# A change to a kernel

A Trainium2 kernel in raw Bass. Each change is traced through the code before it is run; then its result is given, and at the end why.

## The inputs

The reference program's inputs, by name, type and shape:

~~~text
x: float32 [1, 48, 128, 128]
L0_conv_qkv_w: float32 [144, 48]
L0_conv_dw_w: float32 [144, 1, 3, 3]
L0_conv_proj_w: float32 [48, 48]
L0_conv_temperature: float32 [1, 1, 1]
L1_conv_w_in: float32 [288, 48]
L1_conv_w_dw: float32 [288, 1, 3, 3]
L1_conv_fft_mask: float32 [288, 1, 1, 8, 5]
L1_conv_w_out: float32 [48, 144]
L2_conv_A_log: float32 [192, 192]
L2_conv_D_param: float32 [192]
L2_conv_W_B: float32 [192, 192]
L2_conv_b_B: float32 [192]
L2_conv_W_C: float32 [192, 192]
L2_conv_b_C: float32 [192]
L2_conv_W_dt: float32 [192, 192]
L2_conv_b_dt: float32 [192]
L3_conv_w1_off: float32 [48, 48, 3, 3]
L3_conv_b1_off: float32 [48]
L3_conv_w2_off: float32 [4, 48, 1, 1]
L3_conv_b2_off: float32 [4]
L3_conv_w1_mod: float32 [48, 48, 3, 3]
L3_conv_b1_mod: float32 [48]
L3_conv_w2_mod: float32 [48, 48, 1, 1]
L3_conv_b2_mod: float32 [48]
~~~

## The kernel

This version passes the check below. Parts that the changes do not touch are left out, as marked.

~~~python
import numpy as np
from contextlib import ExitStack
import concourse.bass as bass
from concourse import mybir
F32 = mybir.dt.float32
BF16 = mybir.dt.bfloat16
F16 = mybir.dt.float16
I32 = mybir.dt.int32
U32 = mybir.dt.uint32
ALU = mybir.AluOpType
ACT = mybir.ActivationFunctionType
AX = mybir.AxisListType
ds = bass.ds
# ... lines 14 to 21 left out
BLK = 512
P = 128
# ... lines 24 to 26 left out
    def sb(self, name, shape, dt=F32):
        return self.ctx.enter_context(self.nc.sbuf_tensor(f"{self.tag}_{name}", shape, dt))
# ... lines 29 to 121 left out
def wait_past(eng, sem, value):
    if not isinstance(value, int) or value > 0:
        eng.wait_ge(sem, value)
# ... lines 125 to 130 left out
        rows = x_split[0:SPAN, ds((row0 + dy) * W, 4 * W)].rearrange("c (r w) -> c r w", w=W)
        o0, o1 = max(0, -dx), W - max(0, dx)
        for half in range(2):
# ... lines 134 to 145 left out
QUADS = KQUARTER // KT
UNITS = 2 * QUADS
# ... lines 148 to 165 left out
        ln = Names(nc, layer, "a")
# ... lines 167 to 194 left out
        scale = n.sb("scale", [P, 2 * C + 8])
# ... lines 196 to 199 left out
        loaded, proj_loaded, cleared, padded, prepared = (n.sem(s) for s in (
            "loaded", "proj_loaded", "cleared", "padded", "prepared"))
# ... lines 202 to 356 left out
    for k, (half, dy, dx, source) in enumerate(steps):
# ... lines 358 to 363 left out
def project_qkv(nc, image, norm, out_w, halves, values, x_split, x_pair, qk_split, v_split, ones, most):
    with ExitStack() as ctx:
# ... lines 366 to 369 left out
        unit = n.sb("unit", [SPAN, BLK])
# ... lines 371 to 378 left out
        cleared, x_high, lowered_dve, lowered_act, x_low = (n.sem(s) for s in (
            "cleared", "x_high", "lowered_dve", "lowered_act", "x_low"))
        qk_conv, v_conv, squared, norms, rooted, inverse, unit_ready, hi_ready, lo_ready = (n.sem(s) for s in (
            "qk_conv", "v_conv", "squared", "norms", "rooted", "inverse", "unit_ready", "hi_ready", "lo_ready"))
# ... lines 383 to 514 left out
        def _(act):
            def split_high(k):
                nc.scalar.activation(x_split[LO, QUARTERS[k]], image[HI, QUARTERS[k]], ACT.Identity, bias=shift,
                                     scale=rstd).then_inc(x_high, 1)
            def lower(k):
                nc.scalar.activation(image[LO, QUARTERS[k]], image[HI, QUARTERS[k]], ACT.Identity, bias=shift,
                                     scale=rstd).then_inc(lowered_act, 1)
# ... lines 522 to 550 left out
def attend(nc, image, halves, values, out_scale, bound, temp, stats):
    with ExitStack() as ctx:
# ... lines 553 to 565 left out
        sums = n.ps("sums", [P, 2, BLK])
# ... lines 567 to 628 left out
        def _(pe):
            def score(n):
                b, g, slot = n // QUADS, n % QUADS, n // QUADS % 2
                if g == 0:
                    pe.wait_ge(q_loaded[slot], 128 * (b // 2 + 1))
# ... lines 634 to 645 left out
            def weigh_high(u):
                b, g, slot = u // UNITS, u % UNITS, u // UNITS % 2
# ... lines 648 to 655 left out
            def weigh_low(u):
                g, slot = u % UNITS, u // UNITS % 2
# ... lines 658 to 671 left out
        def _(act):
# ... lines 673 to 679 left out
            for u in range(ALL_UNITS):
                act.wait_ge(scores_ready, u + 1)
                wait_past(act, used, u + 1 - RING)
                nc.scalar.activation(prob[:, u % RING, :], scores[:, u % SLOTS_S, :], ACT.Exp, bias=bound[:, 0:1],
                                     scale=temp[:, 0:1]).then_inc(prob_ready, 1)
# ... lines 685 to 688 left out
        def _(dve):
            def low(u):
# ... lines 691 to 734 left out
PATCH = 8
HALF = PATCH // 2
# ... lines 737 to 740 left out
SLAB = PATCH + 2
# ... lines 742 to 750 left out
def patch_filter_layer(nc, image, gmean, norm, sems, ident, d, stats, kept_image, kept):
    with ExitStack() as ctx:
# ... lines 753 to 776 left out
        loaded, masks_loaded, dwa_loaded, cleared, made = (n.sem(s) for s in (
            "loaded", "masks_loaded", "dwa_loaded", "cleared", "made"))
        staged, turned, turned_copied, spectrum, spectrum_copied, mixed, masked, inverted, placed, halo = (
            n.sem(s) for s in ("staged", "turned", "turned_copied", "spectrum", "spectrum_copied", "mixed", "masked",
# ... lines 781 to 785 left out
        def load_masks(sp):
            for dst, src in ((mask[0:64, :], d["mask"]), (mask[64:P, :], d["mask"]), (mask2[0:64, :], d["mask_mirror"]),
                             (mask2[64:P, :], d["mask_mirror"])):
                sp.dma_start(dst, src).then_inc(masks_loaded, 16)
# ... lines 790 to 804 left out
        def make_diagonals(act):
            act.wait_ge(dwa_loaded, 16)
            for t in range(TAPS):
                nc.scalar.activation(diag[:, t, :], ident[:, :], ACT.Copy, scale=dwa[:, t:t + 1]).then_inc(made, 1)
# ... lines 809 to 836 left out
        def _(pe):
            def depthwise(k, ph, taps):
                for t in taps:
# ... lines 840 to 843 left out
                    for out, row0, nrow in ((ps_d, 0, HALF), (ps_m, HALF, PE_ROWS - HALF)):
                        src = slab_a[:, ph, t // 3 + row0:t // 3 + row0 + nrow, t % 3:t % 3 + W]
# ... lines 846 to 858 left out
            def transform(r, hf, ph, conv, out):
# ... lines 860 to 878 left out
                for t in range(4):
                    wait_past(pe, masked, q * 4 + max(0, t - 1))
                    nc.tensor.matmul(ps_y[:, t % 2, 0:MIX], spec[:, t, :], w_in[:, :], start=True,
                                     stop=True).then_inc(mixed, 1)
                for b, c0 in ((0, 0), (1, P)):
                    use = hf * 3 + b
                    wait_past(pe, placed, q * 3 + b - 1)
                    for t in range(4):
                        if b == 0:
                            pe.wait_ge(masked, q * 4 + t + 1)
# ... lines 889 to 921 left out
        def _(act):
            def stage(r, hf):
                q = r * 2 + hf
                wait_past(act, turned, q)
                src = image[HI, ds(r * (PATCH * W) + W, PATCH * W)].rearrange(
                    "c (y p x) -> c p y x", y=PATCH, x=PATCH)[:, 8 * hf:8 * hf + 8]
                dst = staged_x.rearrange("c (p y x) -> c p y x", y=PATCH, x=PATCH)
                nc.scalar.activation(dst, src, ACT.Identity, bias=norm[HI, 1:2], scale=norm[HI, 0:1]).then_inc(staged, 1)
# ... lines 930 to 940 left out
            def place(r, hf, ph, b):
# ... lines 942 to 945 left out
                if b < 2:
                    slab = (slab_a, slab_b)[b]
                    dst = slab[:, ph, 2:SLAB, columns].rearrange("c y (p x) -> c y p x", x=PATCH)
                    src = ps_i[:, use % 2, :].rearrange("c (p y x) -> c y p x", y=PATCH, x=PATCH)
                else:
                    dst = slab_c[:, ph, 2:HALF + 2, columns].rearrange("c y (p x) -> c y p x", x=PATCH)
                    src = ps_i[0:SPAN, use % 2, 0:BLK // 2].rearrange("c (p y x) -> c y p x", y=HALF, x=PATCH)
                nc.scalar.copy(dst, src).then_inc(placed, 1)
# ... lines 954 to 1023 left out
        def _(dve):
            def tap(sem, acc, slab, w, k, t, ph, row0, nrow):
                if t > 0:
                    dve.wait_ge(sem, k * TAPS + t)
                src = slab[:, ph, row0 + t // 3:row0 + t // 3 + nrow, t % 3:t % 3 + W]
                out = acc[:, ph, 0:nrow, :]
                if t == 0:
                    ins = nc.vector.tensor_scalar(out, src, w[:, t:t + 1], None, ALU.mult)
                else:
                    ins = nc.vector.scalar_tensor_tensor(out=out, in0=src, scalar=w[:, t:t + 1], in1=out,
                                                         op0=ALU.mult, op1=ALU.add)
                ins.then_inc(sem, 1)
# ... lines 1036 to 1067 left out
            def count(j):
                dve.wait_ge(added, j + 2)
                nc.vector.bn_stats(stats[HI, ds(j, 1), :].rearrange("c a b -> c (a b)"),
                                   image[HI, ds(j * BLK + W, BLK)]).then_inc(counted, 1)
            def mix(r, hf):
                q = r * 2 + hf
                for t in range(4):
# ... lines 1075 to 1077 left out
                    nc.vector.tensor_tensor(ym[:, t, :], ps_y[:, t % 2, 0:MIX], mask[:, :], ALU.mult).then_inc(masked, 1)
# ... lines 1079 to 1129 left out
D = C * WIN * WIN
D1 = D - P
NT = H // WIN
L = NT * NT
HALF_D = D // 2
GD = 6
NG = D // GD
CH = 1024
# ... lines 1138 to 1145 stand in the diff
SIGMOID_1 = float(1.0 / (1.0 + np.exp(-1.0)))
def scan_layer(nc, image, gmean, norm, sems, ident, d, stats, kept_image, kept):
    parts = nc.dram_tensor("parts", [D, 2, 3, L], BF16, kind="Internal").ap()
    y_rows = nc.dram_tensor("y_rows", [D, L], F32, kind="Internal").ap()
# ... lines 1150 to 1156 stand in the diff
    return y_rows, skip_rows, kept_image, returned
def project_tokens(nc, image, gmean, norm, sems, d, b_c, parts, skip_rows, kept, stats):
    with ExitStack() as ctx:
        n = Names(nc, ctx, "t")
        w_bc = n.sb("w_bc", [SPAN, WIN, 4, P])
        w_dt = n.sb("w_dt", [SPAN, WIN, D])
        w_u = n.sb("w_u", [SPAN, WIN, D])
        bias_bc = n.sb("bias_bc", [P, 4])
# ... lines 1165 to 1169 left out
        first = n.sb("first", [HALF_D, 2, BLK])
# ... lines 1171 to 1173 left out
        both = n.sb("both", [HALF_D, 2, BLK])
        rest = n.sb("rest", [HALF_D, 2, 2, BLK])
        part = n.sb("part", [HALF_D, 2, 3, 2, BLK], BF16)
        names = ("loaded", "cleared", "paired_dve", "paired_act", "dt_ready", "u_ready", "bc_ready", "bc_copied",
                 "absolute", "exponential", "logarithm", "softened", "positive", "softplus", "delta_u", "skipped",
                 "split", "low_split", "skip_stored", "part_stored0", "part_stored1")
        (loaded, cleared, paired_dve, paired_act, dt_ready, u_ready, bc_ready, bc_copied,
         absolute, exponential, logarithm, softened, positive, softplus, delta_u, skipped,
         split, low_split, skip_stored, part_stored0, part_stored1) = (n.sem(s) for s in names)
        part_stored = [part_stored0, part_stored1]
        nblk = L // BLK
        nload = 9
        def load_weights(sp):
            for dst, src in ((bias_bc[:, :], d["b_bc"]), (bias_dt[:, :], d["b_dt"]), (skip_w[:, :], d["skip"])):
                sp.dma_start(dst, src).then_inc(loaded, 16)
            sp.wait_ge(cleared, 3)
            for dst, src in ((w_bc, d["w_bc"]), (w_dt, d["w_dt"]), (w_u, d["w_pick"])):
                for rows, places in ((LO, slice(0, WIN)), (HI, slice(WIN, 2 * WIN))):
                    sp.dma_start(dst[rows], src[:, places]).then_inc(loaded, 16)
            sp.wait_ge(kept, 16 * 2 * NPR)
            sp.wait_ge(loaded, 16 * nload)
# ... lines 1195 to 1203 stand in the diff
            pool.wait_ge(cleared, 7)
        group_norm(nc, "gn2", image, gmean, norm, sems, False, beside_sync=load_weights, beside_pool=clear,
                   stats_ready=stats)
        ps_b = n.ps("ps_b", [P, 4, BLK])
        ps_dt = n.ps("ps_dt", [HALF_D, 2, BLK])
        ps_u = n.ps("ps_u", [HALF_D, 2, BLK])
        block = ctx.enter_context(nc.Block())
# ... lines 1211 to 1214 left out
        def _(sp):
            def tokens(i):
                for half in range(2):
                    rows = slice(half * HALF_D, (half + 1) * HALF_D)
                    sp.wait_ge(skipped, i * 2 + half + 1)
                    sp.nop(nofuse=True)
                    sp.dma_start(skip_rows[rows, ds(i * BLK, BLK)], skip[:, :]).then_inc(skip_stored, 16)
                    for k in range(3):
                        if k < 2:
                            sp.wait_ge(split, i * 6 + half * 3 + (1, 3)[k])
# ... lines 1225 to 1227 left out
                        sp.dma_start(parts[rows, :, k, ds(i * BLK, BLK)], part[:, half, k, :, :]).then_inc(
# ... lines 1229 to 1235 left out
        def _(pool):
            def low_parts(i):
                for half in range(2):
                    nlow = i * 4 + half * 2
                    pool.wait_ge(split, i * 6 + half * 3 + 3)
# ... lines 1241 to 1248 left out
        def _(pe):
            def project(out, w, i):
                for b in range(WIN):
                    rows = image[0:SPAN, ds(i * (16 * W) + W, 16 * W)].rearrange(
# ... lines 1253 to 1256 left out
            def deltas(i, first=False):
                for half in range(2):
# ... lines 1259 to 1261 left out
                    f = slice(half * HALF_D, (half + 1) * HALF_D)
                    project(ps_dt[:, half, :], lambda b: w_dt[:, b, f], i).then_inc(dt_ready, 1)
            def inputs(i, first=False):
                for half in range(2):
                    if not first:
                        pe.wait_ge(skipped, (i - 1) * 2 + half + 1)
                    pe.nop(nofuse=True)
                    f = slice(half * HALF_D, (half + 1) * HALF_D)
                    project(ps_u[:, half, :], lambda b: w_u[:, b, f], i).then_inc(u_ready, 1)
# ... lines 1271 to 1277 stand in the diff
            pe.wait_ge(paired_act, 1)
            deltas(0, True)
            stats(0, True)
            pe.wait_ge(paired_dve, 5)
            pe.wait_ge(paired_act, 3)
            deltas(1)
            inputs(0, True)
# ... lines 1285 to 1291 left out
        def _(act):
            def first_absolute(i):
                act.wait_ge(dt_ready, i * 2 + 2)
                wait_past(act, softened, i * 2)
                for half in range(2):
                    nc.scalar.activation(first[:, half, :], ps_dt[:, half, :], ACT.Abs,
                                         bias=bias_dt[:, half:half + 1]).then_inc(absolute, 1)
            def second_absolute(j):
                act.wait_ge(softened, j * 2 + 2)
                wait_past(act, softplus, j * 2)
                for half in range(2):
                    nc.scalar.activation(second[:, half, :], once[:, half, :], ACT.Abs,
                                         bias=bias_two[:, half:half + 1]).then_inc(absolute, 1)
            def exponentials(i, levels):
                for level, t in levels:
                    act.wait_ge(absolute, i * 4 + level * 2 + 2)
                    nc.scalar.activation(t[:, :, :], t[:, :, :], ACT.Exp, scale=-1.0).then_inc(exponential, 1)
            def logarithms(i, levels):
                for level, t in levels:
                    act.wait_ge(exponential, i * 2 + level + 1)
                    nc.scalar.activation(t[:, :, :], t[:, :, :], ACT.Ln, bias=1.0).then_inc(logarithm, 1)
            def copy_stats(i, ks):
# ... lines 1314 to 1326 stand in the diff
                first_absolute(i)
                exponentials(i, levels)
                copy_stats(i, (0, 1))
                logarithms(i, levels)
                copy_stats(i, (2, 3))
            act.sem_inc(absolute, 2)
            act.sem_inc(exponential, 1)
            act.sem_inc(logarithm, 1)
            for k in (0, 2, 3):
                nc.scalar.activation(rows_of(HI, k, 1), rows_of(HI, k, 1), ACT.Identity, bias=norm[HI, 1:2],
                                     scale=norm[HI, 0:1]).then_inc(paired_act, 1)
# ... lines 1338 to 1349 left out
        def _(dve):
# ... lines 1351 to 1363 left out
            def finish(j):
                for half in range(2):
# ... lines 1366 to 1369 left out
                    wait_past(dve, split, nsplit)
# ... lines 1371 to 1376 left out
                    nc.vector.tensor_scalar(skip[:, :], ps_u[:, half, :], skip_w[:, half:half + 1], SIGMOID_1,
# ... lines 1378 to 1380 left out
                    nc.vector.tensor_copy(part[:, half, 0, :, :], both[:, :, :]).then_inc(split, 1)
                    dve.wait_ge(split, nsplit + 1)
                    wait_past(dve, low_split, j * 4 + half * 2 - 2)
                    nc.vector.tensor_tensor(rest[:, half, :, :], both[:, :, :], part[:, half, 0, :, :],
                                            ALU.subtract).then_inc(split, 1)
                    dve.wait_ge(split, nsplit + 2)
                    nc.vector.tensor_copy(part[:, half, 1, :, :], rest[:, half, :, :]).then_inc(split, 1)
# ... lines 1388 to 1391 left out
            for k, part_k, a in ((1, LO, 0), (1, HI, 1), (2, LO, 0), (3, LO, 0)):
                pair(part_k, k, a)
# ... lines 1394 to 1400 left out
                finish(i - 1)
                rectify(i)
            finish(nblk - 1)
def scan(nc, image, d, b_c, parts, y_rows, kept_image, returned):
    with ExitStack() as ctx:
        n = Names(nc, ctx, "h")
# ... lines 1407 to 1421 stand in the diff
        y = n.ps("y", [P, BLK])
        picked = n.ps("picked", [P, BLK])
        loaded, decayed, negated = n.sem("loaded"), n.sem("decayed"), n.sem("negated")
        y_stored = [n.sem("y_stored0"), n.sem("y_stored1")]
        rows_loaded = [n.sem("rows_loaded0"), n.sem("rows_loaded1")]
        names = ("delta_ready", "du_ready", "du_copied", "keep_ready", "drive_ready", "state_ready", "unit_ready",
                 "extracted", "selected", "y_copied")
        (delta_ready, du_ready, du_copied, keep_ready, drive_ready, state_ready, unit_ready, extracted, selected,
         y_copied) = (n.sem(s) for s in names)
        with nc.Block() as block:
            @block.sync
            def _(sp):
                for dst, src in ((decay[:, :], d["a_log"]), (spread_f, d["spread"]), (diagonal[:, :], d["diagonal"]),
                                 (pick[:, :], d["pick"])):
                    sp.dma_start(dst, src).then_inc(loaded, 16)
                sp.wait_ge(loaded, 64)
            @block.scalar
# ... lines 1439 to 1442 left out
            def _(dve):
# ... lines 1444 to 1446 left out
                nc.vector.memset(picked[:, :], 0.0).then_inc(negated, 1)
# ... lines 1448 to 1454 left out
        halves = [slice(h * BLK, (h + 1) * BLK) for h in range(CH // BLK)]
        @block.sync
        def _(sp):
            def load(g, c):
                wait_past(sp, delta_ready, g * STEPS + SLOTS * (c - 1))
                wait_past(sp, du_ready, g * STEPS + SLOTS * (c - 1))
                sp.nop(nofuse=True)
                src = parts[ds(g * GD, GD), :, :, c * CH:(c + 1) * CH].rearrange("f a p l -> (f a p) l")
                sp.dma_start(rows[0:ROWS_G, c % 2, :], src).then_inc(rows_loaded[c % 2], 16)
# ... lines 1464 to 1474 stand in the diff
                        load(g, c)
                    if c >= 2:
                        for half in range(2):
                            store(g, c - 2, half)
                    elif not first:
                        for half in range(2):
                            store(g - 1, NCH + c - 2, half)
            load(0, 0)
            load(0, 1)
            group(0, first=True)
            with sp.Fori(1, NG) as g:
                group(g)
            for c in range(NCH - 2, NCH):
# ... lines 1488 to 1494 stand in the diff
                s, c, slot = g * STEPS + k, k // SLOTS % NCH, k % SLOTS
                if slot == 0:
                    pe.wait_ge(rows_loaded[c % 2], (g * (NCH // 2) + k // SLOTS // 2 + 1) * 16)
                wait_past(pe, state_ready, s - 1)
                for cols in halves:
                    last = nc.tensor.matmul(keep[:, k % 2, cols], spread[:, 0, slot, :], rows[:, c % 2, cols],
                                            start=True, stop=True)
                last.then_inc(delta_ready, 1)
            def delta_u(g, k):
                s, c, slot = g * STEPS + k, k // SLOTS % NCH, k % SLOTS
                if slot == 0:
                    pe.wait_ge(rows_loaded[c % 2], (g * (NCH // 2) + k // SLOTS // 2 + 1) * 16)
                wait_past(pe, du_copied, s)
                for cols in halves:
                    last = nc.tensor.matmul(du[:, cols], spread[:, 1, slot, :], rows[:, c % 2, cols],
# ... lines 1510 to 1545 stand in the diff
                for k in range(STEPS):
                    if not last or k + 2 < STEPS:
                        delta_u(g, k + 2)
                    if not last or k + 1 < STEPS:
                        delta(g, k + 1)
                    slot_steps(g, k // SLOTS, k % SLOTS, first)
            delta_u(0, 0)
            delta(0, 0)
            delta_u(0, 1)
            for g in range(NG):
                group(g, first=g == 0, last=g == NG - 1)
            for k in range(SLOTS):
                slot_steps(NG, 0, k)
        @block.scalar
        def _(act):
            def copy_du(g, k):
                s = g * STEPS + k
                act.wait_ge(du_ready, s + 1)
                wait_past(act, drive_ready, s - 2)
                nc.scalar.copy(du_sb[k % 3], du[:, :]).then_inc(du_copied, 1)
            def exponential(g, k):
                s = g * STEPS + k
                act.wait_ge(delta_ready, s + 1)
                nc.scalar.activation(keep[:, k % 2, :], keep[:, k % 2, :], ACT.Exp,
# ... lines 1570 to 1578 stand in the diff
                        copy_du(g, k + 2)
                    if not last or k + 1 < STEPS:
                        exponential(g, k + 1)
                    c, slot = k // SLOTS, k % SLOTS
                    if slot in (5, 8) and not (first and c == 0):
                        gy, cy = (g, c - 1) if c else (g - 1, NCH - 1)
                        copy_y(gy, cy, (slot - 5) // 3)
# ... lines 1586 to 1588 left out
            for g in range(NG):
                group(g, first=g == 0, last=g == NG - 1)
            act.wait_ge(state_ready, NG * STEPS)
            act.wait_ge(unit_ready, (NG * NCH - 1) * UNITS_Y)
            for k in range(2):
                px = slice(k * NPIX // 4, (k + 1) * NPIX // 4)
                act.dma_start(image[HI, W + px.start:W + px.stop], kept_image[:, px]).then_inc(returned[k], 16)
            for half in range(2):
                copy_y(NG - 1, NCH - 1, half)
        @block.vector
        def _(dve):
            def recur(g, k):
                s, c, slot = g * STEPS + k, k // SLOTS, k % SLOTS
                if slot == 0:
                    wait_past(dve, unit_ready, (g * NCH + c - 1) * UNITS_Y)
                dve.wait_ge(drive_ready, s + 1)
                dve.wait_ge(keep_ready, s + 1)
                initial = 0.0 if c == 0 else state[1 - c % 2][:, slot, CH - 1:CH]
                nc.vector.tensor_tensor_scan(out=state[c % 2][:, slot, :], data0=keep[:, k % 2, :],
# ... lines 1608 to 1624 stand in the diff
                    recur(g, k)
            for g in range(NG):
                group(g, first=g == 0)
            for slot in range(SLOTS):
                slot_extract(NG, 0, slot)
        @block.gpsimd
        def _(pool):
            def group(g):
                for k in range(STEPS):
                    s, c, slot = g * STEPS + k, k // SLOTS, k % SLOTS
                    pool.wait_ge(du_copied, s + 1)
                    wait_past(pool, state_ready, s - 2)
                    b = b_c[0 if slot < GD else 1]
                    nc.gpsimd.tensor_tensor(drive[k % 3], du_sb[k % 3], b[:, c * CH:(c + 1) * CH],
                                            ALU.mult).then_inc(drive_ready, 1)
            for g in range(NG):
# ... lines 1641 to 1662 left out
NTILE, PER = L // P, 4
NSUM = NTILE // PER
def box_layer(nc, image, gmean, norm, sems, ident, d, stats, out, y_rows, skip_rows, kept_image, returned):
    cells = nc.dram_tensor("cells", [NPIX, PAIR_ROW], F32, kind="Internal").ap()
    with ExitStack() as ctx:
# ... lines 1668 to 1674 left out
        b1 = n.sb("b1", [SPAN, 1])
# ... lines 1676 to 1682 left out
        columns, running, down = table_part[:, 0], table_part[:, 1], table_part[:, 2:4]
# ... lines 1684 to 1697 left out
        (cleared, loaded, absolute, made, summed, weights_made, rows_scaled, weights_split) = (n.sem(name) for name in (
            "cleared", "loaded", "absolute", "made", "summed", "weights_made", "rows_scaled", "weights_split"))
# ... lines 1700 to 1708 left out
        weighed, reduced, divided, turned, added, stored = (n.sem(name) for name in (
            "weighed", "reduced", "divided", "turned", "added", "stored"))
        pads = (slice(0, W), slice((1 + H) * W, (2 + H) * W))
        with ExitStack() as joining, nc.Block() as block:
# ... lines 1713 to 1726 left out
            def _(sp):
# ... lines 1728 to 1734 left out
                for dst, src in ((w1[:, :, LO], d["w1_off"]), (w1[:, :, HI], d["w1_mod"]), (b1[LO, :], d["b1_off"]),
# ... lines 1736 to 1739 left out
                    sp.dma_start(dst, src).then_inc(loaded, 16)
# ... lines 1741 to 1745 left out
            def _(pool):
# ... lines 1747 to 1752 left out
                def make(ins):
                    ins.then_inc(made, 1)
# ... lines 1755 to 1783 left out
            def _(pe):
                for k in range(NTILE):
# ... lines 1786 to 1790 left out
                    for place in range(4):
                        src = y_in[:, g % 2, k % PER, :].rearrange("p (c q) -> p q c", q=4)[:, place]
# ... lines 1793 to 1801 left out
            def _(dve):
# ... lines 1803 to 1808 left out
                for k in range(NTILE):
# ... lines 1810 to 1812 left out
                    for a in range(WIN):
                        px = image[HI, W + k * 4 * W:W + (k + 1) * 4 * W].rearrange(
                            "c (y a x b) -> c a y x b", a=WIN, b=WIN, x=NT)[:, a]
                        src = turned_y[:, k % 4, 2 * a:2 * a + 2, :].rearrange("c b (y x) -> c y x b", x=NT)
                        nc.vector.tensor_tensor(px, src, px, ALU.add).then_inc(y_added, 1)
# ... lines 1818 to 1830 left out
        def split_weights(pool):
            inv = row_scale[:, SPAN:2 * SPAN]
            nc.gpsimd.tensor_tensor(w1, w1, inv.unsqueeze(1).broadcast_to([C, 9, SPAN]), ALU.mult).then_inc(weights_made, 1)
# ... lines 1834 to 1848 left out
        def _(sp):
# ... lines 1850 to 1854 left out
            for i in range(NGROUP):
                sp.wait_ge(added, i + 1)
                sp.dma_start(out[:, i * BLK:(i + 1) * BLK], image[HI, i * BLK + W:(i + 1) * BLK + W]).then_inc(stored, 16)
            sp.wait_ge(stored, 16 * NGROUP)
# ... lines 1859 to 1943 left out
        def _(act):
            def split_high(k):
                nc.scalar.activation(x_split[LO, quarters[k]], image[HI, quarters[k]], ACT.Identity, bias=norm[HI, 1:2],
                                     scale=norm[HI, 0:1]).then_inc(x_high, 1)
            def lower(k):
                nc.scalar.activation(image[LO, quarters[k]], image[HI, quarters[k]], ACT.Identity, bias=norm[HI, 1:2],
                                     scale=norm[HI, 0:1]).then_inc(lower_act, 1)
            def activate(i):
                act.wait_ge(convolved, i + 1)
                wait_past(act, headed, i - 1)
                nc.scalar.activation(act1[:, i % 2, :], ps_c[:, i % 2, :], ACT.Gelu, bias=b1[:, 0:1],
                                     scale=back[:, 0:1]).then_inc(activated, 1)
# ... lines 1956 to 1969 left out
            for split in w_split:
                nc.scalar.copy(split[HI, :, :], split[LO, :, :]).then_inc(weights_split, 1)
# ... lines 1972 to 1994 left out
        def _(dve):
# ... lines 1996 to 2025 left out
            def row(y):
# ... lines 2027 to 2029 left out
                nc.vector.tensor_tensor(prod[:, :, :], got[:, s, :].rearrange("p (k c) -> p k c", c=C),
                                        weight[:, y, :].unsqueeze(2).broadcast_to([P, 16, C]), ALU.mult).then_inc(weighed, 1)
# ... lines 2032 to 2088 left out
class Boxes:
# ... lines 2090 to 2102 left out
        self.part = n.sb("x_part", [P, r, 2, 2, 2])
        self.area = n.sb("x_area", [P, H])
    def then(self, ins):
        self.count += 1
        ins.then_inc(self.step, 1)
# ... lines 2108 to 2112 left out
        rows = slice(y0, y1)
# ... lines 2114 to 2139 left out
    def weights(self, y0, y1):
        nc, then, r = self.nc, self.then, y1 - y0
        edge, pos, cell, fraction, part, size = (self.edge[:, 0:r], self.pos[:, 0:r], self.cell[:, 0:r], self.above[:, 0:r],
                                                 self.part[:, 0:r], self.size[:, 0:r])
        rows = slice(y0, y1)
# ... lines 2145 to 2152 left out
        for ey in range(2):
            for dy in range(2):
                dst = self.weight[:, rows, 8 * ey:8 * ey + 8].rearrange("p y (e b s) -> p y e b s", b=2, s=2)
# ... lines 2156 to 2161 left out
    def scales(self, p):
        rows = slice(p * PIECE_Y, (p + 1) * PIECE_Y)
# ... lines 2164 to 2166 left out
        self.then(tt(scales, scales, self.area[:, rows].unsqueeze(2).broadcast_to([P, PIECE_Y, C]), ALU.mult))
        self.then(self.nc.vector.reciprocal(scales, scales))
def real_fourier(m=PATCH):
    half = m // 2
# ... lines 2171 to 2173 left out
    y, x = np.meshgrid(np.arange(m), np.arange(m), indexing="ij")
    rows, freqs = [], []
    for ky, kx in pairs:
        a = 2 * np.pi * (ky * y + kx * x) / m
        rows += [np.cos(a).ravel() * np.sqrt(2) / m, np.sin(a).ravel() * np.sqrt(2) / m]
        freqs += [(ky, kx)] * 2
    for ky, kx in alone:
        rows.append(np.cos(2 * np.pi * (ky * y + kx * x) / m).ravel() / m)
        freqs.append((ky, kx))
    return np.array(rows), freqs
def constants():
    basis, _ = real_fourier()
    two = np.zeros((P, P))
    two[0:64, 0:64] = two[64:P, 64:P] = basis
    pixel = (np.arange(W, dtype=np.float32) + np.float32(0.5)) / np.float32(W) * np.float32(2) - np.float32(1)
    group = np.zeros((SPAN, SPAN), np.float32)
    group[64:, 64:] = np.kron(np.eye(C // 3), np.full((3, 3), 1 / 3))
    spread = np.zeros((GD, 2, 3, 2, SLOTS, P), np.float32)
    for f in range(GD):
        low, columns = (f, slice(0, HALF_K)) if f < GD // 2 else (f - GD // 2, slice(HALF_K, P))
        for kind in range(2):
            spread[f, kind, :, kind, f, :] = 1
            spread[f, kind, :, kind, GD + low, columns] = 1
# ... lines 2197 to 2203 stand in the diff
            pick[c, place, c, place] = 1
    pick = pick.reshape(C, 4, D)
    return {
        "gmean": group,
        "ident": np.eye(P, dtype=np.float32),
# ... lines 2209 to 2215 stand in the diff
        "fourier_fwd": np.ascontiguousarray(two.T).astype(np.float32),
    }
def mix_order(a, axis):
    a = np.moveaxis(a, axis, -1)
    out = np.zeros(a.shape[:-1] + (MIX,), a.dtype)
    out[..., 0:P] = a[..., 0:P]
    out[..., P:2 * P] = a[..., HID:HID + P]
# ... lines 2223 to 2225 left out
def host_layout(i):
    f = np.ascontiguousarray
# ... lines 2228 to 2232 left out
    def tiles(w):
        return np.stack([w[..., 0:P], np.concatenate([w[..., P:D]] * 2, -1)], -2)
    a = i["L2_conv_A_log"]
    first = a[:, 0:P].reshape(NG, GD, P)
    last = a[:, P:D].reshape(NG, 2, GD // 2, D1).transpose(0, 2, 1, 3).reshape(NG, GD // 2, P)
    a_log = np.concatenate([first, last], 1).reshape(NG * SLOTS, P).T
# ... lines 2239 to 2288 left out
        rows = scan_layer(nc, image, gmean, norm, sems, ident, d, stats, kept_image, kept)
# ... lines 2290 to 2301 left out
~~~

## The check

Each version is built for the chip and then run in the instruction-level simulator with its race detector on. The run must end, and the outputs must be finite and agree with the reference within bounds. A version can fail by a data race, a semaphore race, a deadlock, NaN or inf, wrong values, a read of memory that it has not written, or a refusal by the build. The simulator fills memory that was never written with NaN and refuses most reads of bytes that still belong to an earlier tile.

## Change 1, to the kernel above

~~~diff
--- before.py
+++ after.py
@@ -1138,8 +1138,12 @@
 NCH = L // CH
 SLOTS = GD + GD // 2
 STEPS = SLOTS * NCH
-TB = 32
+TB = 16
 UNIT = GD * TB
+HALF_UNITS = 4
+PAIRS = BLK // (2 * TB)
+PADDED = PAIRS * 3 * TB
+SECTIONS = BLK // (HALF_UNITS * TB)
 UNITS_Y = CH // P
 ROWS_G = GD * 2 * 3
 HALF_K = P // 2
@@ -1150,7 +1154,7 @@
     skip_rows = nc.dram_tensor("skip_rows", [D, L], F32, kind="Internal").ap()
     with ExitStack() as layer:
         ln = Names(nc, layer, "s")
-        b_c = [ln.sb(name, [P, L]) for name in ("b0", "b1", "c0", "c_even", "c_odd")]
+        b_c = [ln.sb(name, [P, L]) for name in ("b0", "b1")] + [ln.sb(name, [P, L // BLK, PADDED]) for name in ("c0", "c1")]
         project_tokens(nc, image, gmean, norm, sems, d, b_c, parts, skip_rows, kept, stats)
         returned = [ln.sem(f"returned{k}") for k in range(4)]
         scan(nc, image, d, b_c, parts, y_rows, kept_image, returned)
@@ -1195,9 +1199,10 @@
         def clear(pool):
             for t in (w_bc[:, :, :, :], w_dt[:, :, :], w_u[:, :, :]):
                 nc.gpsimd.memset(t, 0.0).then_inc(cleared, 1)
-            for k, t in enumerate((b_c[3][HALF_K:P, :], b_c[4][0:HALF_K, :])):
+            for k, t in enumerate((b_c[2], b_c[3])):
                 pool.wait_ge(cleared, 3 + k)
-                nc.gpsimd.memset(t, 0.0).then_inc(cleared, 1)
+                gaps = t[:, :, :].rearrange("p h (j e t) -> p (h j) e t", e=3, t=TB)[:, :, 1, :]
+                nc.gpsimd.memset(gaps, 0.0).then_inc(cleared, 1)
             pool.wait_ge(loaded, 16 * nload)
             nc.gpsimd.tensor_scalar(bias_neg[:, :], bias_dt[:, :], -1.0, None, ALU.mult).then_inc(cleared, 1)
             nc.gpsimd.tensor_scalar(bias_two[:, :], bias_dt[:, :], 2.0, None, ALU.mult).then_inc(cleared, 1)
@@ -1271,7 +1276,7 @@
             def stats(i, first=False):
                 for k in range(4):
                     if not first:
-                        pe.wait_ge(bc_copied, (i - 1) * 5 + (1, 2, 3, 5)[k])
+                        pe.wait_ge(bc_copied, (i - 1) * 4 + k + 1)
                     pe.nop(nofuse=True)
                     project(ps_b[:, k, :], lambda b: w_bc[:, b, k, :], i).then_inc(bc_ready, 1)
             pe.wait_ge(paired_dve, 1)
@@ -1314,13 +1319,13 @@
                 for k in ks:
                     act.wait_ge(bc_ready, i * 4 + k + 1)
                     act.nop(nofuse=True)
-                    if k < 3:
-                        nc.scalar.activation(b_c[k][:, ds(i * BLK, BLK)], ps_b[:, k, :], ACT.Identity,
-                                             bias=bias_bc[:, k:k + 1]).then_inc(bc_copied, 1)
+                    dst, src = b_c[k], ps_b[:, k, :]
+                    if k < 2:
+                        dst = dst[:, ds(i * BLK, BLK)]
                     else:
-                        for to, part_k in ((3, slice(0, HALF_K)), (4, slice(HALF_K, P))):
-                            nc.scalar.activation(b_c[to][part_k, ds(i * BLK, BLK)], ps_b[part_k, k, :], ACT.Identity,
-                                                 bias=bias_bc[part_k, k:k + 1]).then_inc(bc_copied, 1)
+                        dst = dst[:, ds(i, 1), :].rearrange("p h (j e t) -> p (h j) e t", e=3, t=TB)[:, :, 0:3:2, :]
+                        src = src.rearrange("p (e j t) -> p j e t", e=2, t=TB)
+                    nc.scalar.activation(dst, src, ACT.Identity, bias=bias_bc[:, k:k + 1]).then_inc(bc_copied, 1)
             levels = ((0, second), (1, first))
             def step(i):
                 second_absolute(i - 1)
@@ -1407,15 +1412,15 @@
         decay = n.sb("decay", [P, NG * SLOTS])
         spread = n.sb("spread", [P, 2, SLOTS, P], BF16)
         diagonal = n.sb("diagonal", [P, TB])
-        pick = n.sb("pick", [P, 4])
+        pick = n.sb("pick", [P, SECTIONS])
         rows = n.sb("rows", [P, 2, CH], BF16)
         state_odd = n.sb("state_odd", [P, SLOTS, CH])
-        y_sb = n.sb("y_sb", [P, 2, UNIT])
+        y_sb = n.sb("y_sb", [P, HALF_UNITS * UNIT])
         room = [image[:, W + k * CH:W + (k + 1) * CH] for k in range(NPIX // CH)]
         state_even = image[:, W:W + SLOTS * CH].rearrange("p (s t) -> p s t", t=CH)
         state = [state_even, state_odd[:, :, :]]
         drive, du_sb = room[SLOTS:SLOTS + 3], room[SLOTS + 3:SLOTS + 6]
-        masked = [room[SLOTS + 6][:, k * 2 * UNIT:(k + 1) * 2 * UNIT] for k in range(2)]
+        masked = [room[SLOTS + 6][:, k * HALF_UNITS * UNIT:(k + 1) * HALF_UNITS * UNIT] for k in range(2)]
         spread_f = state_odd[0:ROWS_G, 0:2 * SLOTS * P // CH + 1, :].rearrange("p s t -> p (s t)")[:, 0:2 * SLOTS * P]
         keep = n.ps("keep", [P, 2, CH])
         du = n.ps("du", [P, CH])
@@ -1464,11 +1469,10 @@
             def store(g, c, half):
                 sp.wait_ge(y_copied, (g * NCH + c) * 2 + half + 1)
                 sp.nop(nofuse=True)
-                for q in range(4):
-                    t0 = c * CH + half * BLK + q * P
-                    dst = y_rows[ds(g * GD, GD), t0:t0 + P].rearrange("f (b t) -> b f t", t=TB)
-                    sp.dma_start(dst, y_sb[32 * q:32 * q + 4, half, :].rearrange(
-                        "b (f t) -> b f t", t=TB)).then_inc(y_stored[half], 16)
+                t0, run = c * CH + half * BLK, HALF_UNITS * TB
+                dst = y_rows[ds(g * GD, GD), t0:t0 + BLK].rearrange("f (r x) -> r f x", x=run)
+                src = y_sb[32 * half:32 * half + SECTIONS, :].rearrange("r (f x) -> r f x", x=run)
+                sp.dma_start(dst, src).then_inc(y_stored[half], 16)
             def group(g, first=False):
                 for c in range(NCH):
                     if not (first and c < 2):
@@ -1488,7 +1492,7 @@
                 for half in range(2):
                     store(NG - 1, c, half)
             for stored in y_stored:
-                sp.wait_ge(stored, NG * NCH * 64)
+                sp.wait_ge(stored, NG * NCH * 16)
         @block.tensor
         def _(pe):
             def delta(g, k):
@@ -1510,36 +1514,35 @@
                                             start=True, stop=True)
                 last.then_inc(du_ready, 1)
             def unit(g, c, q):
-                h = state[c % 2]
-                w = (g * NCH + c) * UNITS_Y + q
+                h, half, u = state[c % 2], q // HALF_UNITS, q % HALF_UNITS
                 if q == 0:
                     pe.wait_ge(state_ready, (g * NCH + c + 1) * SLOTS)
-                if q % 2 == 0:
-                    wait_past(pe, extracted, (g * NCH + c) * (UNITS_Y // 2) + q // 2)
+                if u == 0:
+                    wait_past(pe, extracted, (g * NCH + c) * 2 + half)
+                low, high = slice(0, HALF_K), slice(HALF_K, P)
                 half_d = GD // 2
-                for stat, d0, d1, s0 in ((2, 0, GD, 0), (3, 0, half_d, GD), (4, half_d, GD, GD)):
-                    for tb in range(4):
-                        t0 = q * P + tb * TB
-                        part = slice(tb * TB, (tb + 1) * TB)
-                        out = y[part, (q % 2) * UNIT + d0 * TB:(q % 2) * UNIT + d1 * TB].rearrange("p (f t) -> p f t", t=TB)
-                        last = nc.tensor.matmul(out, b_c[stat][:, c * CH + t0:c * CH + t0 + TB],
-                                                h[:, s0:s0 + d1 - d0, t0:t0 + TB], start=stat == 2, stop=stat == 4)
+                for stat, k, d0, d1, s0 in ((2, slice(0, P), 0, GD, 0), (3, low, 0, half_d, GD), (3, high, half_d, GD, GD)):
+                    for e in range(2):
+                        for tb in range(4):
+                            t0 = half * BLK + (e * 4 + tb) * HALF_UNITS * TB + u * TB
+                            col = (tb * HALF_UNITS + u) * 3 * TB + e * TB
+                            out = y[tb * 2 * TB:(tb + 1) * 2 * TB, u * UNIT + d0 * TB:u * UNIT + d1 * TB].rearrange(
+                                "p (f t) -> p f t", t=TB)
+                            last = nc.tensor.matmul(out, b_c[stat][k, c * 2 + half, col:col + 2 * TB],
+                                                    h[k, s0:s0 + d1 - d0, t0:t0 + TB],
+                                                    start=stat == 2 and e == 0, stop=k is high and e == 1)
                 last.then_inc(unit_ready, 1)
             def select(g, c, i):
-                e = (g * NCH + c) * (UNITS_Y // 2) + i
+                e = (g * NCH + c) * 2 + i
                 pe.wait_ge(extracted, e + 1)
-                if i % 2 == 0:
-                    wait_past(pe, y_copied, (g * NCH + c) * 2 + i // 2)
-                for j in range(2):
-                    q = (2 * i + j) % 4
-                    last = nc.tensor.matmul(picked[32 * q:32 * q + 4, 0:UNIT], pick[:, :],
-                                            masked[i % 2][:, j * UNIT:(j + 1) * UNIT], start=True, stop=True)
-                last.then_inc(selected, 1)
+                wait_past(pe, y_copied, e - 1)
+                nc.tensor.matmul(picked[32 * i:32 * i + SECTIONS, 0:HALF_UNITS * UNIT], pick[:, :], masked[i],
+                                 start=True, stop=True).then_inc(selected, 1)
             def slot_steps(g, c, k, first=False):
                 if not (first and c == 0):
                     gy, cy = (g, c - 1) if c else (g - 1, NCH - 1)
-                    if k % 2 == 0 and k >= 2:
-                        select(gy, cy, k // 2 - 1)
+                    if k % HALF_UNITS == 0 and k:
+                        select(gy, cy, k // HALF_UNITS - 1)
                     if k < UNITS_Y:
                         unit(gy, cy, k)
             def group(g, first=False, last=False):
@@ -1570,9 +1573,12 @@
                                      scale=decay[:, ds(g * SLOTS + k // STEPS * SLOTS + k % SLOTS, 1)]).then_inc(keep_ready, 1)
             def copy_y(g, c, half):
                 m = (g * NCH + c) * 2 + half
-                act.wait_ge(selected, 2 * m + 2)
-                wait_past(act, y_stored[half], (g * NCH + c) * 64)
-                nc.scalar.activation(y_sb[:, half, :], picked[:, 0:UNIT], ACT.Copy, scale=SIGMOID_1).then_inc(y_copied, 1)
+                act.wait_ge(selected, m + 1)
+                wait_past(act, y_stored[half], (g * NCH + c) * 16)
+                rows = slice(32 * half, 32 * half + SECTIONS)
+                nc.scalar.activation(y_sb[rows, :].rearrange("r (f u t) -> r u f t", u=HALF_UNITS, t=TB),
+                                     picked[rows, 0:HALF_UNITS * UNIT].rearrange("r (u f t) -> r u f t", f=GD, t=TB),
+                                     ACT.Copy, scale=SIGMOID_1).then_inc(y_copied, 1)
             def group(g, first=False, last=False):
                 for k in range(STEPS):
                     if not last or k + 2 < STEPS:
@@ -1608,17 +1614,18 @@
                                              data1=drive[k % 3], initial=initial, op0=ALU.mult,
                                              op1=ALU.add).then_inc(state_ready, 1)
             def extract(g, c, i):
-                e = (g * NCH + c) * (UNITS_Y // 2) + i
-                dve.wait_ge(unit_ready, (g * NCH + c) * UNITS_Y + 2 * i + 2)
+                e = (g * NCH + c) * 2 + i
+                dve.wait_ge(unit_ready, (g * NCH + c) * UNITS_Y + (i + 1) * HALF_UNITS)
                 wait_past(dve, selected, e - 1)
                 split = "p (f t) -> p f t"
-                nc.vector.tensor_tensor(masked[i % 2].rearrange(split, t=TB), y[:, 0:2 * UNIT].rearrange(split, t=TB),
-                                        diagonal[:, :].unsqueeze(1).broadcast_to([P, 2 * GD, TB]),
+                nc.vector.tensor_tensor(masked[i].rearrange(split, t=TB),
+                                        y[:, 0:HALF_UNITS * UNIT].rearrange(split, t=TB),
+                                        diagonal[:, :].unsqueeze(1).broadcast_to([P, HALF_UNITS * GD, TB]),
                                         ALU.mult).then_inc(extracted, 1)
             def slot_extract(g, c, slot, first=False):
-                if slot % 2 == 0 and slot >= 2 and not (first and c == 0):
+                if slot % HALF_UNITS == 0 and slot and not (first and c == 0):
                     gy, cy = (g, c - 1) if c else (g - 1, NCH - 1)
-                    extract(gy, cy, slot // 2 - 1)
+                    extract(gy, cy, slot // HALF_UNITS - 1)
             def group(g, first=False):
                 for k in range(STEPS):
                     slot_extract(g, k // SLOTS, k % SLOTS, first)
@@ -2197,7 +2204,8 @@
     spread = spread.reshape(ROWS_G, 2 * SLOTS * P)
     place_in_block = np.arange(P)
     diagonal = (place_in_block[:, None] % TB == np.arange(TB)[None, :]).astype(np.float32)
-    block_of = (place_in_block[:, None] // TB == np.arange(4)[None, :]).astype(np.float32)
+    section = place_in_block // TB % 2 * 4 + place_in_block // (2 * TB)
+    section_of = (section[:, None] == np.arange(SECTIONS)[None, :]).astype(np.float32)
     pick = np.zeros((C, 4, C, 4), np.float32)
     for c in range(C):
         for place in range(4):
@@ -2209,7 +2217,7 @@
         "fourier_inv": (two / 2).astype(np.float32),
         "spread": spread,
         "diagonal": diagonal,
-        "pick": block_of,
+        "pick": section_of,
         "w_pick": pick,
         "triangle": np.ascontiguousarray(np.stack([np.triu(np.ones((P, P), np.float32), -k) for k in range(2)], 1)),
         "centre": np.ascontiguousarray(np.stack(np.broadcast_arrays(pixel[:, None], pixel[None, :]), -1)),
~~~

### Trace

1. Hunks in order.
- Constants: TB 32→16, hence UNIT 96; new HALF_UNITS 4, PAIRS 16, PADDED 768, SECTIONS 8.
- `b_c`: three [P, L] tiles become two [P, L//BLK, PADDED] tiles.
- `clear`: memsets the gaps of c0 and c1.
- `stats`: `bc_copied` counted by 4.
- `copy_stats`: padded destination for k of 2 and 3.
- `scan`: `pick`, `y_sb`, `masked` reshaped.
- `store`: one DMA, so 16 per store; the final wait follows.
- `unit`, `select`, `slot_steps`: 32-column stationary operands, K halves of c1, two selects per chunk.
- `copy_y`: partitions 32*half to +8.
- `extract`: two per chunk. Host: `section_of`.

2. Shapes. `a_log` needs P = 2*D1, so D1 is 64 and D is 192; `pick` has D = 4C, so C is 48, WIN is 2 and NG is 32. The parts shown fit L = 4096, so NCH = 4 and there are 8 blocks. The three old C tiles took 3*16384 = 49152 B per partition; the new two take 2*8*768*4 = 49152 B. `y_sb` stays at 1536 B. `pick` gains 16 B and `diagonal` loses 64 B. PSUM keeps keep 4, du 2, y 1, picked 1, eight banks.

3. Clearing. `(j e t)` with e=3, t=16 gives j=16; position 1 of each triple is zeroed, and h and j merge since 16*48 = 768. The memsets move `cleared` 3→4→5, the two bias operations make 7, and `pool.wait_ge(cleared, 7)` still holds.

4. Filling. For k=2 and k=3 the source is `p (e j t) -> p j e t`, [P,16,2,16], and the destination takes `0:3:2`, also [P,16,2,16]. Column e*256+j*16+t lands at j*48+32*e+t. Are all 128 rows of c1 written? Yes, one activation covers all of them, where two halves were used before. Every byte thus has a writer, either memset or activation. Each block increments `bc_copied` four times in order k=0..3; PE waits `(i - 1) * 4 + k + 1`, matching. Any use of `bc_copied` in left-out lines cannot be tested.

5. Unit arithmetic. For u=0, tb=0, e=0, col is 0: 16 C columns then 16 zeros; data time is half*512. For e=1, col is 16: zeros, then the second section; data time is half*512+256. For tb=3, u=3: j=15, col 720 or 736, the last ending at 768; times 240 and 496, equal to j*16 and 256+j*16. The window stays inside the row, and stationary and moving times agree. Outputs sit on partitions 32*tb to +32, columns u*96 to +96, at most 384 of 512.

6. Accumulation flags. Does a later `start` damage an open group? Per unit and tb, start falls only on stat 2, e=0, which covers all 96 columns. The PSUM page of the Trainium skill says this clears bits over the bank and that quadrant. The next start there belongs to unit u+1, after unit u's matmuls, so earlier sums are complete and only bits go. e=1 adds zeros to the first 16 rows and values to the others. `k is high` compares the same slice object, so stop is set as intended; stop has no effect on the chip.

7. Row halves of c1. Low uses partitions 0..63 for both operands, high 64..127 for both; slots 6..8 hold features 0..2 low and 3..5 high, as `spread` lays out. Columns are 0..47 for low and 48..95 for high. These are now different row tiles writing one y bank. The same skill page warns that different row tiles may not access one bank at the same time. Order: low e=0 tb 0..3, low e=1 tb 0..3, high e=0 tb 0..3. The immediate boundary goes quadrant 3 to quadrant 0, with three matmuls between two writes of one quadrant. No semaphore separates them, and the TensorE page says matmuls in distinct row groups can overlap, although they start and end in program order. This stays a real hazard in principle; the printed lines do not show overlap in the same quadrant, though the bank-level warning is not closed.

8. y and masked reuse. At u=0 PE waits `extracted` past (chunk)*2+half, meaning every earlier half has been read. DVE waits `unit_ready` at chunk*8+4 or +8. Masked buffer i was last read by select e-2; `wait_past(dve, selected, e - 1)` covers it. Masked holds 2*384 = 768 of 1024 columns of room 15.

9. Schedule by hand. PE slots 0..3 issue units 0..3; DVE extracts half 0 at slot 4; PE slot 4 selects 0 then issues unit 4; slots 5..7 issue the rest; slot 8 extracts and selects half 1. Does slot 4 cycle? PE's delta for step 5 needs state count 4, from recurrences 0..3, which DVE issues before the extract. ACT copies at slots 5 and 8, after its exponential, and selects come at PE slots 4 and 8. No cycle is found. The tail `slot_steps(NG, 0, k)` gives both selects, and DVE's tail gives both extracts.

10. picked. Select e waits `y_copied` at e-1, so copy e-2, on the same quadrant, has ended. Copy e-1 may still read quadrant 1-i while PE writes quadrant i, notably in the tail. The skill measured different quadrants of one bank as clean, so the bytes and the bank rule both hold.

11. Output. `section` is e*4+tb, which is time order in 64s; the diagonal keeps t = p%16. `copy_y` turns (u f t) into (f u t), so each f has 64 contiguous times. The source [8,6,64] matches destination `r f x`. One store per half adds 16; ACT waits (chunk)*16, so chunk 0 skips and chunk 1 waits 16. The final 32*4*16 = 2048 agrees. Only rows written by ACT are read by the DMA, at start partitions 0 and 32.

12. Return of the image. The ACT wait for unit count (128-1)*8 leaves only the last, odd chunk outstanding, whose state is `state_odd`. Room 15 belongs to a later quarter whose returning DMA is in left-out lines; those waits cannot be tested.

13. Weighing. Index maps, counts and buffer reuse all agree. The riskiest new access is the pair of row halves of c1 into one y bank, followed by unseen waits on counts that halved. The first is limited by in-order matmuls and by the tb order, which separates repeated quadrants. No fault that occurs on every schedule was found; the forecast is a pass, with a bank conflict as the chief alternative.

Verdict before the run: it passes the check (chance of passing: 69 in 100).

### Result

The version failed with a data race.

~~~text
PsumBankConflict: PSUM bank conflict (core 0): PE WRITE(h_y) and the earlier PE WRITE(h_y) both use PSUM bank 6, partitions 0-31, and nothing orders them: the earlier instruction is PE instruction #35329 and engine PE is only synchronized with PE instructions through #35310. PSUM collision: two Tensor Engine matmuls from different row tiles (stationary operands at SBUF partitions 0 and 64, tiling mode 64x32) write the same PSUM bank quadrant (partitions 0-31 and 0-31) without ordering. The PE array runs different row tiles of one tiling mode concurrently; on trn2 this is NRT error 1004 (PSUM_COLLISION) at 4 or more fp32 columns per matmul and silently wrong sums at 1-2 columns.
Prior Instruction I-57288 :  PE Matmult out=[dt.float32@h_y_set:[[512, 32], [1, 48]]] in=[dt.float32@k_image_set+6528:[[17408, 64], [1024, 3], [1, 16]], dt.float32@s_c1_set+16:[[6144, 64], [1, 32]]] start_tensor_calc=False stop_tensor_calc=False tile_size=(64, 32) tile_position=(0, 0) 
Current Instruction I-57292 :  PE Matmult out=[dt.float32@h_y_set+48:[[512, 32], [1, 48]]] in=[dt.float32@k_image_set+1120384:[[17408, 64], [1024, 3], [1, 16]], dt.float32@s_c1_set+393216:[[6144, 64], [1, 32]]] start_tensor_calc=False stop_tensor_calc=False tile_size=(64, 32) tile_position=(64, 0) 
~~~

## Trying a fix

Step 7 found it: I-57288 is low, `e` 1, `tb` 0 at tile position (0, 0); I-57292 is high, `e` 0, `tb` 0 at (64, 0). Both write bank 6, partitions 0-31. Low must complete before high, and high before the next unit's low.

~~~diff
--- before.py
+++ after.py
@@ -1428,4 +1428,5 @@
         picked = n.ps("picked", [P, BLK])
         loaded, decayed, negated = n.sem("loaded"), n.sem("decayed"), n.sem("negated")
+        low_ready = n.sem("low_ready")
         y_stored = [n.sem("y_stored0"), n.sem("y_stored1")]
         rows_loaded = [n.sem("rows_loaded0"), n.sem("rows_loaded1")]
@@ -1516,4 +1517,5 @@
             def unit(g, c, q):
                 h, half, u = state[c % 2], q // HALF_UNITS, q % HALF_UNITS
+                w = (g * NCH + c) * UNITS_Y + q
                 if q == 0:
                     pe.wait_ge(state_ready, (g * NCH + c + 1) * SLOTS)
@@ -1523,4 +1525,8 @@
                 half_d = GD // 2
                 for stat, k, d0, d1, s0 in ((2, slice(0, P), 0, GD, 0), (3, low, 0, half_d, GD), (3, high, half_d, GD, GD)):
+                    if k is low:
+                        wait_past(pe, unit_ready, w)
+                    if k is high:
+                        pe.wait_ge(low_ready, w + 1)
                     for e in range(2):
                         for tb in range(4):
@@ -1532,4 +1538,6 @@
                                                     h[k, s0:s0 + d1 - d0, t0:t0 + TB],
                                                     start=stat == 2 and e == 0, stop=k is high and e == 1)
+                    if k is low:
+                        last.then_inc(low_ready, 1)
                 last.then_inc(unit_ready, 1)
             def select(g, c, i):
~~~

The last low matmul of unit `w` raises `low_ready` to `w + 1` before any high matmul starts; `unit_ready` at `w` closes the return from high to the next low. Matmuls complete in order, so one increment covers four quadrants. Both waits count increments issued earlier by PE, so they add no cycle. The patch takes one more semaphore. The remaining risk is a hidden second fault, chiefly left-out waits on the halved counts. Chance of passing: 85 in 100.

The patched version passed the check.

The run confirms that the order the patch adds satisfies the check; it was not run on a chip. The wait on `low_ready` cures the reported pair. The wait on `unit_ready` was not tested alone, and where `u` is 0 the `extracted` wait already gives its order. The patch gives up overlap of the two row tiles and keeps the layout of the change. No other printed place needs mending.

## Why change 1 failed

The rule is on the PSUM page of the Trainium skill: two writes from different row tiles of one tiling mode into one bank and quadrant need synchronization between them, here even at disjoint columns. Before the change every product into `y` read all 128 rows, with zeros in half of `c_even` and `c_odd`, so there was one row tile.

A chip would likely be harmed: that page measured error 1004 from four fp32 columns, and these write 48. This kernel on a chip: not run.

The trace in hindsight. Step 7 found the place and quoted the rule, then set it aside: "the printed lines do not show overlap in the same quadrant". Its recount, three matmuls between two writes of one quadrant, was right and should have ended the matter, because none of them carries a wait. Step 13 then let the fault be "limited by in-order matmuls and by the tb order". Starting and finishing in order still permits overlap: the TensorE page has row tiles run concurrently, with starts about 4 ns apart. The three matmuls between write other column tiles, so they need not hold the fourth back.

Step 7 also tested only the boundary from low to high. Within a half, high of one unit to low of the next had no completion wait either; from one half to the next, the wait on `extracted` at `u == 0` orders them. The patched version waits at both boundaries.

The counts in steps 2, 5, 8 and 11 hold on recount.

To carry over. When a change slices a matmul's contraction so that different row tiles of one tiling mode write one PSUM bank quadrant, look for a completion wait or an explicit drain wherever one such row tile follows another, in both directions; program order on PE and disjoint columns do not replace it.
